# A change to a kernel

A Trainium2 kernel in raw Bass for eight cores. Each change is traced through the code before it is run; then its result is given, and at the end why.

## The inputs

The reference program's inputs, by name, type and shape, before any split over the cores:

~~~text
x: float32 [128, 64, 512]
cond_2048: float32 [128, 512]
L0_cond_coupling: float32 [512, 512]
L0_cond_bias: float32 [512]
L1_cond_W_emb: float32 [512, 1024]
L1_cond_b_emb: float32 [1024]
L1_cond_g_norm: float32 [512]
L1_cond_W_qkv: float32 [512, 1536]
L1_cond_g_q: float32 [32]
L1_cond_g_k: float32 [32]
L1_cond_W_out: float32 [512, 512]
~~~

## The kernel

This version passes the check below. Parts that the changes do not touch are left out, as marked.

~~~python
from contextlib import ExitStack
import numpy as np
import concourse.bass as bass
from concourse import mybir
F32 = mybir.dt.float32
F32R = mybir.dt.float32r
F16 = mybir.dt.float16
I32 = mybir.dt.int32
ALU = mybir.AluOpType
ACT = mybir.ActivationFunctionType
AX = mybir.AxisListType
CORES = 8
P = 128
DT, EPSILON, ALPHA, BETA, CLAMP = 0.01, 0.08, 0.7, 0.8, 20.0
HEADS, EPS = 16, 1e-6
STAGES = 4
P_SHIFT = ALPHA / BETA
def rk4_weights():
    q1, q2, q3, q4, p, drive = np.eye(6)
    half = 0.5 * DT
# ... lines 21 to 26 left out
    base = [
        q1 + half * (drive - p),
        q1 + half * (drive - p2),
        q1 + DT * (drive - p3),
        (q2 + 2 * q3 + q4 - q1) / 3.0 + DT / 6.0 * (drive - p4),
    ]
    step = [half, half, DT, DT / 6.0]
    return step, base, p_next
def fhn_attention_program():
    B, T, N = 16, 64, 512
    C = N // P
    CB = C * B
    HALF = CB // 2
    D = N // HEADS
    HG = P // D
    G = HEADS // HG
    HP = HEADS // 2
    TT = P // B
    TILES = T // TT
# ... lines 46 to 52 left out
    STEP, BASE, PNEXT = rk4_weights()
    Q1, Q2, Q3, Q4, PP, DR = range(6)
    STEP_IN = [STEP[3], STEP[0], STEP[1], STEP[2]]
    GAIN = [[float(BASE[s][i] * STEP_IN[i] / STEP[s]) for i in range(4)] for s in range(4)]
    PGAIN = [float(BASE[s][PP] / STEP[s]) for s in range(4)]
    QTOP = [float(PNEXT[i] * STEP_IN[i]) for i in range(4)]
    PTOP = float(PNEXT[PP])
# ... lines 60 to 77 left out
    out = nc.dram_tensor("out", (B, T, N), F32, kind="ExternalOutput").ap()
    x1_scratch = nc.dram_tensor("x1_scratch", (B, T, N), F32, kind="Internal").ap()
    v_scratch = nc.dram_tensor("v_scratch", (B, 2, T, N), F32, kind="Internal").ap()
    with ExitStack() as ctx:
        def sb(name, shape, dt=F32):
            return ctx.enter_context(nc.sbuf_tensor(name, shape, dt))
        def sem(name):
# ... lines 85 to 96 stand in the diff
        ps_S = psum[:, 2:4, :].rearrange("p a n -> p (a n)")
        ps_PT = psum[:, 4:6, :].rearrange("p a n -> p (a n)")
        ident = sb("ident", [P, P])
        ident_16 = sb("ident_16", [P, P], F16)
        ones = sb("ones", [P, P])
        minus_half = sb("minus_half", [P, 1])
        coup_f32 = sb("coup_f32", [P, C, N])
        coup_hi = sb("coup_hi", [P, C, N], F16)
        coup_lo = sb("coup_lo", [P, C, N], F16)
# ... lines 106 to 122 left out
        scale = sb("scale", [P, 1])
        unscale = sb("unscale", [P, 1])
        q_scale = sb("q_scale", [P, STAGES])
        sq_scale = sb("sq_scale", [P, STAGES])
        q_limit = sb("q_limit", [P, 2])
        p_limit = sb("p_limit", [P, 2])
# ... lines 129 to 135 stand in the diff
        tanh_first = sb("tanh_first", [P, C, B], F16)
# ... lines 137 to 152 stand in the diff
        x1_tile = [sb(f"x1_tile{k}", [P, C, B, TT]) for k in range(2)]
        x1_sq = sb("x1_sq", [P, C, P])
        x1_sq_sum = sb("x1_sq_sum", [P, P])
        mean_sq = sb("mean_sq", [P, 1])
# ... lines 157 to 161 left out
        x1_row = sb("x1_row", [P, N])
# ... lines 163 to 195 left out
        ident_zero, ident_ready, ones_ready, half_ready, zeros_ready = (
            sem(n) for n in ("ident_zero", "ident_ready", "ones_ready", "half_ready", "zeros_ready"))
        max_ready1, maxT_ready, row_max_ready, max_spread, scale_step, scale_ready, scalars_ready = (
            sem(n) for n in ("max_ready1", "maxT_ready", "row_max_ready", "max_spread", "scale_step", "scale_ready",
                             "scalars_ready"))
        coup_hi_ready, coup_lo_ready, bias_ready = sem("coup_hi_ready"), sem("coup_lo_ready"), sem("bias_ready")
        emb_done, emb_step, emb_ready = sem("emb_done"), sem("emb_step"), sem("emb_ready")
        wqkv_hi_ready, wqkv_lo_ready = sem("wqkv_hi_ready"), sem("wqkv_lo_ready")
        wout_hi_ready, wout_lo_ready = sem("wout_hi_ready"), sem("wout_lo_ready")
# ... lines 205 to 219 stand in the diff
        x1_turned, x1_row_ready, qkv_done, shift_rows_ready = (
            sem(n) for n in ("x1_turned", "x1_row_ready", "qkv_done", "shift_rows_ready"))
        qk_scaled, v_scaled, qk_row_ready, v_row_ready = (
            sem(n) for n in ("qk_scaled", "v_scaled", "qk_row_ready", "v_row_ready"))
        x1_stored, v_stored = sem("x1_stored"), sem("v_stored")
        qk_sq_ready, qk_sum_ready, head_eps_ready, head_rms_ready, qk_normed = (
            sem(n) for n in ("qk_sq_ready", "qk_sum_ready", "head_eps_ready", "head_rms_ready", "qk_normed"))
        qk_turned, QT_ready, KT_ready = sem("qk_turned"), sem("QT_ready"), sem("KT_ready")
        v_loaded, x1_loaded, y_stored = (
            [sem(f"{n}{k}") for k in range(2)] for n in ("v_loaded", "x1_loaded", "y_stored"))
        KT_diag_act, KT_diag_dve, S_ready, max_ready, shifted_ready, probs_ready = (
            sem(n) for n in ("KT_diag_act", "KT_diag_dve", "S_ready", "max_ready", "shifted_ready", "probs_ready"))
        sum_ready, rcp_ready, PT_ready, PT_copied, O_ready, o_ready, oT_ready = (
            sem(n) for n in ("sum_ready", "rcp_ready", "PT_ready", "PT_copied", "O_ready", "o_ready", "oT_ready"))
        oT_hi_ready, oT_lo_ready, Y_ready, Y_copied, resid_ready, y_ready = (
            sem(n) for n in ("oT_hi_ready", "oT_lo_ready", "Y_ready", "Y_copied", "resid_ready", "y_ready"))
        def x_wait(eng, t):
            eng.wait_ge(x_in[t * XCH // T], 16)
        def tanh_of(n):
            return tanh_f32[n % 2] if n % STAGES else tanh_step[n // STAGES % 2]
# ... lines 240 to 247 stand in the diff
            return x1_tile[tile % 2][:, :, :, :].rearrange("p c b t -> p c (b t)")
        def by_step(a):
            return a.rearrange("p (b t) -> p b t", t=TT)
        def to_steps(a):
            return a.unsqueeze(2).to_broadcast([P, B, TT])
        def one_in_two(a, e):
# ... lines 254 to 268 stand in the diff
        PART_PIECES = C * N // PIECE
        WQKV_AT, WOUT_AT = 5, 66
        GAINS_AT, DIAG_ZERO_AT = [54, 55], [169, 173]
        WQKV_LO_AT = [7 + k for k in range(len(QKV_PIECES))]
# ... lines 273 to 328 left out
        def _(pe):
            def background(slot):
                if EMB_AT <= slot < EMB_AT + 2 * C * C // EMB_PER_SLOT:
                    if slot == EMB_AT:
                        pe.wait_ge(wemb_in, 16)
                    for j in range(EMB_PER_SLOT):
                        chunk, k = divmod((slot - EMB_AT) * EMB_PER_SLOT + j, C)
                        to = (ps_shift, ps_gain)[chunk // C][:, chunk % C, :]
                        chunk = (chunk + C) % (2 * C)
                        mm = pe.matmul(to, wemb_f32[:, k, chunk * P:(chunk + 1) * P], cond_sb[:, k, :],
                                       start=(k == 0), stop=(k == C - 1))
                        if k == C - 1:
                            mm.then_inc(emb_done, 1)
                for tile, i in [(-1, slot - SHIFT_AT + QKV_AT)] + at(slot):
                    if tile >= 0 and i in SUMSQ_AT:
                        sum_squares(tile, [c for c in range(C) if SUMSQ_AT[c] == i])
                    if tile >= 0 and i == TURN_AT:
# ... lines 346 to 366 stand in the diff
                for g in groups:
                    if g == 0:
# ... lines 369 to 376 stand in the diff
            def project(run, lo, hi):
                tile = run - 1
                for j in range(lo // 2, (hi + 1) // 2):
                    part, r = divmod(j, PRODUCTS)
                    n0, n1 = (max(lo, 2 * j) - 2 * j) * N // 2, (min(hi, 2 * j + 2) - 2 * j) * N // 2
                    x_hi, x_lo = xg_hi[run % 2], xg_lo[run % 2]
                    a, w = ((x_hi, wqkv_hi), (x_hi, wqkv_lo), (x_lo, wqkv_hi))[r // C]
                    c = r % C
                    first = part == (1 if tile == LAST else 0)
                    if first and r < C:
                        pe.wait_ge(xg_hi_ready, C * run + c + 1)
                    if first and r >= 2 * C:
                        pe.wait_ge(xg_lo_ready, C * run + c + 1)
                    if r == 0:
                        if run == 0:
                            pe.wait_ge((emb_ready, emb_step, emb_step)[part], 1)
                            pe.wait_ge(wqkv_hi_ready, PART_PIECES * (part + 1))
                        elif run == 1:
# ... lines 395 to 419 stand in the diff
                    products(coup_hi, tanh_first, range(C), range(C), anew=True)
                    pe.wait_ge(ident_16_ready, 1)
                    sum_issued(tanh_first, anew=True)
                    pe.wait_ge(coup_lo_ready, C)
# ... lines 424 to 438 stand in the diff
            pe.wait_ge(row_max_ready, 1)
            pe.wait_ge(ones_ready, 1)
            pe.matmul(psum[:, 7, 0:1], ones[0:1, :], max_row[0:1, P:P + 1], start=True, stop=True).then_inc(max_spread, 1)
            for n in range(INST):
                couple(n)
                background(n)
            for slot in range(INST, INST + LASTS):
                background(slot)
# ... lines 447 to 453 stand in the diff
            project(LAST + 1, 4 * PRODUCTS, 6 * PRODUCTS)
            turn_qk(LAST, 1, range(G), ps_qkv[1])
            turn_qk(LAST, 0, range(G // 2), ps_qkv[0])
            pe.wait_ge(KT_ready, 2 * TILES)
            turn_qk(LAST, 0, range(G // 2, G), ps_qkv[1])
            def scores(i):
                pe.wait_ge(QT_ready, 2 * TILES)
                pe.wait_ge(KT_diag_act, i + 1)
                pe.wait_ge(KT_diag_dve, i + 1)
                for g in range(G):
                    if i and g % (G // 2) == 0:
                        pe.wait_ge(shifted_ready, 2 * i - 1 + g // (G // 2))
                    for b in range(2):
                        mm = pe.matmul(ps_S[b * T:(b + 1) * T, g * HG * T:(g + 1) * HG * T],
# ... lines 468 to 471 left out
            def transpose_probs(i):
                pe.wait_ge(probs_ready, 2 * i + 2)
                for hp in range(HP):
                    mm = pe.transpose(ps_PT[:, hp * P:(hp + 1) * P],
                                      probs[:, 2 * hp:2 * hp + 2, :].rearrange("p h k -> p (h k)"), ident[:, :])
                mm.then_inc(PT_ready, 1)
            def attend(i):
# ... lines 479 to 482 left out
                for hp in range(HP):
                    for b in range(2):
                        mm = pe.matmul(ps_O[i % 2][b * T:(b + 1) * T, hp * 2 * D:(hp + 1) * 2 * D],
# ... lines 486 to 488 left out
            def transpose_o(i):
# ... lines 490 to 492 left out
                for c in range(C):
                    mm = pe.transpose(ps_oT[:, c * P:(c + 1) * P], o_row[:, c * P:(c + 1) * P], ident[:, :])
                mm.then_inc(oT_ready, 1)
            def project_out(i, groups):
                for j in groups:
# ... lines 498 to 504 left out
                    for c in range(C):
                        mm = pe.matmul(ps_Y, a[:, c, :], w[:, c, :], start=(j == 0 and c == 0), stop=(j == 2 and c == C - 1))
# ... lines 507 to 527 left out
        def _(act):
            to_q = [act.alloc_register(f"to_q{s}") for s in range(STAGES)]
            to_sq = [act.alloc_register(f"to_sq{s}") for s in range(STAGES)]
            def background(slot):
                if WQKV_AT <= slot < WQKV_AT + len(QKV_PIECES):
                    c, j = QKV_PIECES[slot - WQKV_AT]
                    cols = slice(j * PIECE, (j + 1) * PIECE)
# ... lines 535 to 537 left out
                if WOUT_AT <= slot < WOUT_AT + len(OUT_PIECES):
                    c, j = OUT_PIECES[slot - WOUT_AT]
                    cols = slice(j * PIECE, (j + 1) * PIECE)
# ... lines 541 to 546 left out
                if slot in SHIFT_COPY_AT:
                    j = SHIFT_COPY_AT.index(slot)
                    part, half = divmod(j, 2)
# ... lines 550 to 552 left out
                for tile, i in at(slot):
                    for c in (c for c in range(C) if SQ_AT[c] == i):
                        act.wait_ge(x1_ready, TT * (tile + 1))
                        if tile:
                            act.wait_ge(sumsq_ready, tile)
                        act.activation(x1_sq[:, c, :], x1_flat(tile)[:, c, :], ACT.Square).then_inc(x1_sq_ready, 1)
                    for c in (c for c in range(C) if HI_AT[c] == i):
                        split_xg(tile, c)
                    if i in ROW_AT:
                        copy_x1_row(tile, ROW_AT.index(i))
# ... lines 563 to 571 stand in the diff
                        act.wait_ge(rms_col_ready, tile + 1)
                        if tile:
                            act.wait_ge(qk_turned, 2 * tile)
                        act.activation(qk_row[:, j * PIECE:(j + 1) * PIECE], ps_qkv[part][:, half * PIECE:(half + 1) * PIECE],
                                       ACT.Copy, scale=rms_col[:, 0:1]).then_inc(qk_scaled, 1)
                    if i in V_COPY_AT:
                        e = V_COPY_AT.index(i)
# ... lines 579 to 590 left out
            def keep_qk(tile, part, bank, halves=range(2)):
                steps = slice(tile * TT, (tile + 1) * TT)
                act.wait_ge(qk_turned, 2 * tile + (part if tile < LAST else 1 - part) + 1)
                if tile == 0:
                    act.wait_ge(gqk_ready, 1)
                    act.wait_ge(wqkv_lo_ready, len(QKV_PIECES))
                for k in halves:
                    turned = bank[:, k * PIECE:(k + 1) * PIECE].rearrange("p (g b t) -> p g b t", g=G // 2, t=TT)
                    for g in range(G // 2):
                        if part == 0:
                            o = act.activation(QT_parts[k][:, g, :, steps], turned[:, g, :, :], ACT.Copy, scale=gqk_col[:, 0:1])
                        else:
                            o = act.activation(KT[:, k * G // 2 + g, :, steps], turned[:, g, :, :], ACT.Copy)
                    o.then_inc((QT_ready, KT_ready)[part], 1)
            def split_xg(tile, c):
                act.wait_ge(xg_ready, C * tile + c + 1)
                if tile:
                    act.wait_ge(qkv_done, 3 * tile)
                act.activation(xg_hi[(tile + 1) % 2][:, c, :], xg[:, c, :], ACT.Copy).then_inc(xg_hi_ready, 1)
            def copy_x1_row(tile, half):
                cols = slice(half * PIECE, (half + 1) * PIECE)
# ... lines 612 to 628 stand in the diff
                    act.wait_ge(moved_ready, t - 1)
                for h in range(2):
                    half = slice(h * HALF, (h + 1) * HALF)
                    act.wait_ge(input_ready, 2 * n + h + 1)
                    act.activation(tanh_of(n)[:, half], stage_in(n)[:, half], ACT.Tanh, scale=to_q[s]).then_inc(tanh_f32_ready, 1)
            act.wait_ge(scale_ready, 1)
            for c in range(C):
                act.activation(coup_hi[:, c, :], coup_f32[:, c, :], ACT.Copy, scale=scale[:, 0:1]).then_inc(coup_hi_ready, 1)
            act.wait_ge(scalars_ready, 1)
            for n in range(INST):
                t, s = divmod(n, STAGES)
                if t == 0:
# ... lines 641 to 651 stand in the diff
                    act.wait_ge(zeros_ready, 3)
                    act.wait_ge(KT_ready, 2 * TILES)
                if i >= 2:
                    act.wait_ge(S_ready, 2 * i - 2)
                for h in range(HG // 2):
                    r = slice(h * D, (h + 1) * D)
                    o = act.activation(KT_diag[i % 2][r, :, :, h, :], KT[r, :, 2 * i:2 * i + 2, :], ACT.Copy)
# ... lines 659 to 714 left out
        def _(dve):
            stt = dve.scalar_tensor_tensor
            def mean_square(tile):
# ... lines 718 to 724 stand in the diff
                if tile:
                    dve.wait_ge(head_eps_ready, 4 * (tile - 1) + j + 1)
                dve.tensor_reduce(head_sum[:, heads], qk_sq[:, j % 2, :].rearrange("p (h d) -> p h d", d=D), AX.X, ALU.add).then_inc(qk_sum_ready, 1)
            def background(slot):
                if slot in GS_AT:
                    scale_and_shift(GS_AT.index(slot))
                if slot in GAINS_AT:
                    head_gains(GAINS_AT.index(slot))
                for tile, i in at(slot):
                    if i == MEAN_AT:
                        mean_square(tile)
                    for j in (j for j in range(4) if HEAD_SUM_AT[j] == i):
                        sum_heads(tile, j)
# ... lines 738 to 752 left out
            def last_tile():
# ... lines 754 to 768 left out
                for k, part in enumerate((1, 0)):
                    cols = slice(part * N, (part + 1) * N)
# ... lines 771 to 791 left out
            def scale_and_shift(step):
                cols = lambda a: a.unsqueeze(2).to_broadcast([P, C, B])
# ... lines 794 to 802 left out
            def head_gains(step):
                if step == 0:
                    dve.wait_ge(gcols_in, 16 * 2 * HG)
                    dve.tensor_tensor(gqk_col[:, :], gq_col[:, :], gk_col[:, :], ALU.mult).then_inc(gqk_step, 1)
                else:
                    dve.wait_ge(gqk_step, 1)
                    dve.tensor_scalar(gqk_col[:, :], gqk_col[:, :], float(D) * float(D) ** -0.5, None, ALU.mult).then_inc(gqk_ready, 1)
            def gather(n, h):
# ... lines 811 to 840 stand in the diff
                if n == 0:
# ... lines 842 to 913 stand in the diff
                tanh_change(n, 1)
                find_own(n)
                add_to_p(t, 3)
                find_known(n)
                clip_p(t)
            def find_scale():
# ... lines 920 to 934 left out
                then(dve.tensor_copy(exponent[:, :], psum[:, 7, 0:1]))
                then(dve.tensor_scalar(bits(exponent), bits(exponent), 0xFF * one, None, ALU.bitwise_and))
                then(dve.tensor_scalar(bits(exponent), bits(exponent), float((127 - 30) * one), float((127 + 50) * one), ALU.max, ALU.min))
                dve.tensor_scalar(bits(scale), bits(exponent), -1.0, float((127 + 14 + 127) * one), ALU.mult, ALU.add).then_inc(scale_ready, 1)
                then(dve.tensor_scalar(bits(unscale), bits(exponent), float(-14 * one), None, ALU.add))
                dve.wait_ge(scale_ready, 1)
                dve.wait_ge(cond_in, 16)
                flat = cond_sb[:, :, :].rearrange("p c b -> p (c b)")
# ... lines 943 to 948 stand in the diff
                    dve.wait_ge(coup_hi_ready, c + 1)
                    stt(coup_lo[:, c, :], coup_f32[:, c, :], scale[:, 0:1], coup_hi[:, c, :], ALU.mult, ALU.subtract).then_inc(coup_lo_ready, 1)
            find_scale()
            for n in range(INST):
                (stage0, stage1, stage2, stage3)[n % STAGES](n // STAGES)
                gather(n, 0)
                gather(n, 1)
            clip_q(T)
# ... lines 957 to 986 left out
            def split_oT(i):
                dve.wait_ge(oT_hi_ready, i + 1)
                flat = "p c n -> p (c n)"
# ... lines 990 to 1022 left out
        def _(pool):
# ... lines 1024 to 1029 left out
            def add_drive0(t):
                pool.wait_ge(drive_ready, t + 1)
                pool.wait_ge(p_ready, t + 1)
                pool.tensor_tensor(pd_part[:, 0, :], drive[:, :], p_state[:, :], ALU.subtract).then_inc(pd_ready, 1)
            def find_moved(t):
                pool.wait_ge(tanh_f32_ready, 2 * STAGES * t + 2)
                if t >= 2:
                    pool.wait_ge(moved_used, t - 1)
                pool.tensor_tensor(tanh_moved[:, :, :].rearrange("p c b -> p (c b)"), tanh_step[t % 2][:, :],
                                   tanh_step[(t - 1) % 2][:, :], ALU.subtract).then_inc(moved_ready, 1)
            def add_drive(t):
# ... lines 1041 to 1049 stand in the diff
                pool.tensor_scalar(head_eps[:, h], head_sum[:, h], D * EPS, None, ALU.add).then_inc(head_eps_ready, pieces)
                pool.wait_ge(head_eps_ready, done + pieces)
                if done >= 4:
                    pool.wait_ge(qk_normed, done - 4 + pieces)
# ... lines 1054 to 1067 left out
            def background(slot):
                for hi, lo, f32, pieces, slots, hi_ready, lo_ready in (
                        (wqkv_hi, wqkv_lo, wqkv_f32, QKV_PIECES, WQKV_LO_AT, wqkv_hi_ready, wqkv_lo_ready),
                        (wout_hi, wout_lo, wout_f32, OUT_PIECES, WOUT_LO_AT, wout_hi_ready, wout_lo_ready)):
                    for k in (k for k in range(len(pieces)) if slots[k] == slot):
                        c, j = pieces[k]
                        cols = slice(j * PIECE, (j + 1) * PIECE)
# ... lines 1075 to 1086 left out
                for tile, i in at(slot):
# ... lines 1088 to 1101 left out
                    for j in (j for j in range(4) if QK_ADD_AT[j] == i):
                        cols = slice(j * PIECE, (j + 1) * PIECE)
# ... lines 1104 to 1194 left out
    for core in range(CORES):
        own = slice(core * b, (core + 1) * b)
# ... lines 1197 to 1203 left out
~~~

## The check

Each version is built for the chip and then run in the instruction-level simulator with its race detector on. The run must end, and the outputs must be finite and agree with the reference within bounds. A version can fail by a data race, a semaphore race, a deadlock, NaN or inf, wrong values, a read of memory that it has not written, or a refusal by the build. The simulator fills memory that was never written with NaN and refuses most reads of bytes that still belong to an earlier tile. The race detector takes semaphore waits and drains, with what follows from them, as order. Queue order serves between TensorE's matmuls and transposes, except in the row-tile case below; on another engine it does not order a compute instruction's write after an earlier compute instruction's read, whatever the distance. It also counts as data races, when nothing orders them, two engines on one PSUM bank and 32-partition quadrant, reads included; two matmuls from different row tiles of one tiling mode into one bank and quadrant; and two Pool instructions in which different Q7 cores both read or both write the same 16 partitions, the cores being counted from each operand's start partition. A wait on an engine's compute instruction covers its earlier compute instructions. Most reads of SBUF or PSUM bytes last written under another tensor's name are refused, padding included.

## Change 1, to the kernel above

~~~diff
--- before.py
+++ after.py
@@ -85,12 +85,15 @@
             return ctx.enter_context(nc.semaphore(name))
         psum = ctx.enter_context(nc.psum_tensor("psum", [P, 8, 512], F32))
         ps_couple = [psum[:, 2 * h, 0:HALF] for h in range(2)]
-        ps_issued = psum[:, 1, 0:CB]
-        ps_turn = psum[:, 3, :]
+        ps_issued = psum[:, 4, 0:CB]
+        ps_sq = psum[:, 3, 0:CB]
+        ps_own_use = psum[:, 1, :].rearrange("p (k x) -> p k x", x=CB)
+        q1, p_sum, own0 = (ps_own_use[:, k, :] for k in range(3))
+        base = ps_own_use[:, 3:3 + STAGES, :]
         def ps_chunk(chunk):
             return psum[:, 2 * (chunk // 2), (chunk % 2) * B:(chunk % 2 + 1) * B]
-        ps_tile = psum[:, 4, :]
-        ps_sumsq = psum[:, 4, 0:1]
+        ps_tile = [psum[:, 4 if tile == TILES - 1 else 6, :] for tile in range(TILES)]
+        ps_sumsq = [a[:, 0:1] for a in ps_tile]
         ps_qkv = [psum[:, 5 + n, :] for n in range(3)]
         ps_shift, ps_gain = (psum[:, 5 + n, 0:CB].rearrange("p (c b) -> p c b", b=B) for n in range(2))
         ps_O, ps_oT, ps_Y = [psum[:, 0, :], psum[:, 6, :]], psum[:, 1, :], psum[:, 7, :]
@@ -129,7 +132,6 @@
         x_all = sb("x_all", [P, T, CB])
         cond_sb = sb("cond_sb", [P, C, B])
         q_first = sb("q_first", [P, CB])
-        q1 = sb("q1", [P, CB])
         stage_out = [sb(f"stage_out{s}", [P, CB]) for s in range(STAGES)]
         tanh_step = [sb(f"tanh_step{k}", [P, CB]) for k in range(2)]
         tanh_f32 = [sb(f"tanh_f32{k}", [P, CB]) for k in range(2)]
@@ -137,16 +139,15 @@
         tanh_moved = sb("tanh_moved", [P, C, B], F16)
         tanh_delta = sb("tanh_delta", [P, C, B], F16)
         p_state = sb("p_state", [P, CB])
-        p_sum = sb("p_sum", [P, CB])
-        q_sq = sb("q_sq", [P, CB])
         x_scaled = sb("x_scaled", [P, CB])
         drive = sb("drive", [P, CB])
         sq_limit = sb("sq_limit", [P, 1])
         p_part = sb("p_part", [P, STAGES, CB])
         pd_part = sb("pd_part", [P, STAGES, CB])
-        q1_part = sb("q1_part", [P, STAGES, CB])
-        base = sb("base", [P, STAGES, CB])
         own = sb("own", [P, CB])
+        q1_copy = sb("q1_copy", [P, CB])
+        base0 = sb("base0", [P, CB])
+        p_first = sb("p_first", [P, CB])
         known = [sb(f"known{k}", [P, CB]) for k in range(2)]
         gs = sb("gs", [P, C, B])
         shift = sb("shift", [P, C, B])
@@ -205,15 +206,13 @@
         gqk_ready, gqk_step = sem("gqk_ready"), sem("gqk_step")
         input_ready, tanh_f32_ready, tanh_first_ready, delta_ready, coupled = (
             sem(n) for n in ("input_ready", "tanh_f32_ready", "tanh_first_ready", "delta_ready", "coupled"))
-        issued_summed, moved_ready, moved_used, ident_16_ready = (
-            sem(n) for n in ("issued_summed", "moved_ready", "moved_used", "ident_16_ready"))
+        moved_ready, moved_used, ident_16_ready = (sem(n) for n in ("moved_ready", "moved_used", "ident_16_ready"))
         sq_ready, own_ready, base_ready, known_ready = (
             sem(n) for n in ("sq_ready", "own_ready", "base_ready", "known_ready"))
         q1_ready, p_ready, p_part_ready, p_sum_first, p_sum_step = (
             sem(n) for n in ("q1_ready", "p_ready", "p_part_ready", "p_sum_first", "p_sum_step"))
-        x_scaled_ready, drive_ready, pd_ready, q1_part_ready = (
-            sem(n) for n in ("x_scaled_ready", "drive_ready", "pd_ready", "q1_part_ready"))
-        base23_ready, base3_step = sem("base23_ready"), sem("base3_step")
+        x_scaled_ready, drive_ready, pd_ready = (sem(n) for n in ("x_scaled_ready", "drive_ready", "pd_ready"))
+        base2_step, base3_step, q1_copied = sem("base2_step"), sem("base3_step"), sem("q1_copied")
         x1_ready, x1_sq_ready, x1_sq_summed, sumsq_ready, mean_ready, rms_col_ready = (
             sem(n) for n in ("x1_ready", "x1_sq_ready", "x1_sq_summed", "sumsq_ready", "mean_ready", "rms_col_ready"))
         xg_ready, xg_hi_ready, xg_lo_ready = sem("xg_ready"), sem("xg_hi_ready"), sem("xg_lo_ready")
@@ -240,8 +239,8 @@
         def stage_in(n):
             return q_first if n == 0 else stage_out[(n - 1) % STAGES]
         LAST = TILES - 1
-        def halves_before(d):
-            return sum(PRODUCT_HALVES[slot % 4] for slot in range(d))
+        def halves_before(d, tile):
+            return min(sum((SHIFT_HALVES if tile < 0 else PRODUCT_HALVES)[slot % 4] for slot in range(d)), 2 * 3 * PRODUCTS)
         def at(slot):
             return [(tile, slot - SLOTS * (tile + 1)) for tile in range(LAST) if 0 <= slot - SLOTS * (tile + 1) < LASTS]
         def x1_flat(tile):
@@ -254,15 +253,15 @@
             return a.rearrange("p (h e d) -> p h e d", e=2, d=D)[:, :, e, :]
         SQ_AT, SUMSQ_AT, MEAN_AT, RMS_AT, TURN_AT, ROW_AT = [2, 2, 3, 3], [4, 5, 5, 5], 6, 7, 7, [9, 10]
         XG_AT, HI_AT, LO_AT = [2, 3, 4, 4], [3, 5, 5, 6], [5, 6, 7, 7]
-        QKV_AT, PRODUCT_HALVES, MOVED_STAGE = 8, [4, 4, 2, 4], 3
+        QKV_AT, PRODUCT_HALVES, SHIFT_HALVES, MOVED_STAGE = 8, [3, 3, 2, 3], [4, 4, 2, 4], 3
         PRODUCTS = 3 * C
-        QK_COPY_AT, V_COPY_AT = [15, 16, 22, 23], [29, 30]
-        QK_ADD_AT, V_ADD_AT = [16, 17, 23, 24], [31, 32]
-        HEAD_SQ_AT, HEAD_SUM_AT, HEAD_ROOT_AT, HEAD_NORM_AT = [18, 19, 25, 26], [20, 24, 28, 32], [21, 25, 29, 33], [22, 27, 30, 35]
-        QT_AT, KT_AT, QT_COPY_AT, KT_COPY_AT = [29, 29, 31, 31], [37, 37, 39, 39], 32, 40
-        LASTS = KT_COPY_AT + 1
+        QK_COPY_AT, V_COPY_AT = [17, 18, 26, 27], [34, 35]
+        QK_ADD_AT, V_ADD_AT = [18, 19, 27, 28], [36, 37]
+        HEAD_SQ_AT, HEAD_SUM_AT, HEAD_ROOT_AT, HEAD_NORM_AT = [20, 21, 28, 29], [21, 22, 29, 30], [22, 23, 30, 31], [24, 25, 32, 33]
+        QT_AT, KT_AT, QT_COPY_AT, KT_COPY_AT = [27, 27, 28, 28], [34, 34, 35, 35], 29, 36
+        LASTS = V_ADD_AT[1] + 1
         EMB_AT, EMB_PER_SLOT, GS_AT, SHIFT_HI_AT, SHIFT_LO_AT, SHIFT_AT = 1, 2, [12, 17, 18], [14, 15, 16, 17], [15, 17, 19, 21], 20
-        SHIFT_COPY_AT = [27, 28, 34, 35, 44, 45]
+        SHIFT_COPY_AT = [27, 28, 34, 35, 42, 43]
         PIECE = 256
         QKV_PIECES = [(c, j) for j in range(3 * N // PIECE) for c in range(C)]
         OUT_PIECES = [(c, j) for j in range(N // PIECE) for c in range(C)]
@@ -346,21 +345,21 @@
                         turn(tile)
                     for part, slots in ((0, QT_AT), (1, KT_AT)):
                         if tile >= 0 and i in slots:
-                            turn_qk(tile, part, [g for g in range(G) if slots[g] == i], ps_turn)
-                    if QKV_AT <= i and halves_before(i - QKV_AT) < 2 * 3 * PRODUCTS:
-                        project(tile + 1, halves_before(i - QKV_AT), min(halves_before(i - QKV_AT + 1), 2 * 3 * PRODUCTS))
+                            turn_qk(tile, part, [g for g in range(G) if slots[g] == i], ps_qkv[0])
+                    if QKV_AT <= i and halves_before(i - QKV_AT, tile) < 2 * 3 * PRODUCTS:
+                        project(tile + 1, halves_before(i - QKV_AT, tile), halves_before(i - QKV_AT + 1, tile))
             def sum_squares(tile, chunks):
                 if tile:
                     pe.wait_ge(x1_row_ready, 2 * tile)
                 for c in chunks:
                     pe.wait_ge(x1_sq_ready, C * tile + c + 1)
-                    mm = pe.matmul(ps_sumsq, x1_sq[:, c, :], ones[:, 0:1], start=(c == 0), stop=(c == C - 1))
+                    mm = pe.matmul(ps_sumsq[tile], x1_sq[:, c, :], ones[:, 0:1], start=(c == 0), stop=(c == C - 1))
                     if c == C - 1:
                         mm.then_inc(sumsq_ready, 1)
             def turn(tile):
                 pe.wait_ge(mean_ready, tile + 1)
                 for c in range(C):
-                    mm = pe.transpose(ps_tile[:, c * P:(c + 1) * P], x1_flat(tile)[:, c, :], ident[:, :])
+                    mm = pe.transpose(ps_tile[tile][:, c * P:(c + 1) * P], x1_flat(tile)[:, c, :], ident[:, :])
                     if c == C - 1:
                         mm.then_inc(x1_turned, 1)
             def turn_qk(tile, part, groups, bank):
@@ -369,8 +368,6 @@
                         pe.wait_ge(qk_normed, 4 * tile + 2 * (part if tile < LAST else 1 - part) + 2)
                         if part and tile < LAST:
                             pe.wait_ge(QT_ready, 2 * tile + 2)
-                        if part == 0 and 0 < tile < LAST:
-                            pe.wait_ge(KT_ready, 2 * tile)
                     mm = pe.transpose(bank[:, g * P:(g + 1) * P], qk_row[:, part * N + g * P:part * N + (g + 1) * P], ident[:, :])
                     if g == G - 1:
                         mm.then_inc(qk_turned, 1)
@@ -395,25 +392,28 @@
                             pe.wait_ge(shift_rows_ready, 2 * (part + 1))
                         elif part < 2:
                             pe.wait_ge(qk_scaled, len(QK_COPY_AT) * (tile - 1) + 2 * (part + 1))
+                            if part == 0:
+                                pe.wait_ge(KT_ready, 2 * tile)
                         else:
                             pe.wait_ge(v_scaled, 2 * tile)
                     if run == 0 and r == C:
                         pe.wait_ge(wqkv_lo_ready, PART_PIECES * (part + 1))
                     mm = pe.matmul(ps_qkv[part][:, n0:n1], a[:, c, :], w[:, c, part * N + n0:part * N + n1],
-                                   start=(r == 0), stop=(r == PRODUCTS - 1))
+                                   start=(r == 0 and n0 == 0), stop=(r == PRODUCTS - 1 and n1 == N), skip_group_check=True)
                     if r == PRODUCTS - 1 and n1 == N:
                         mm.then_inc(qkv_done, 1)
             def couple(n):
                 first, second = range(2), range(2, C)
-                def products(w, x, ks, chunks, anew=False):
+                def products(w, x, ks, chunks, after=None, anew=False):
                     for k in ks:
                         for chunk in chunks:
                             mm = pe.matmul(ps_chunk(chunk), w[:, k, chunk * P:(chunk + 1) * P], x[:, k, :],
                                            start=(anew and k == 0 and chunk % 2 == 0), stop=(k == C - 1), skip_group_check=True)
+                            if after and k == ks[0] and chunk == chunks[0]:
+                                mm._wait_ge(*after)
                     return mm
                 def sum_issued(x, anew=False):
-                    return pe.matmul(ps_issued, ident_16[:, :], x[:, :, :].rearrange("p c b -> p (c b)"),
-                                     start=anew, stop=True, skip_group_check=True)
+                    pe.matmul(ps_issued, ident_16[:, :], x[:, :, :].rearrange("p c b -> p (c b)"), start=anew, stop=True, skip_group_check=True)
                 if n == 0:
                     pe.wait_ge(tanh_first_ready, 1)
                     pe.wait_ge(coup_hi_ready, C)
@@ -424,15 +424,12 @@
                     products(coup_lo, tanh_first, range(C), range(C))
                 pe.wait_ge(input_ready, 2 * n + 2)
                 if n % STAGES == MOVED_STAGE and n > STAGES:
-                    pe.wait_ge(moved_ready, n // STAGES)
-                    products(coup_lo, tanh_moved, range(C), range(C)).then_inc(moved_used, 1)
-                pe.wait_ge(delta_ready, 2 * n + 1)
-                products(coup_hi, tanh_delta, first, first)
-                products(coup_hi, tanh_delta, first, second)
-                pe.wait_ge(delta_ready, 2 * n + 2)
+                    products(coup_lo, tanh_moved, range(C), range(C), after=(moved_ready, n // STAGES)).then_inc(moved_used, 1)
+                products(coup_hi, tanh_delta, first, first, after=(delta_ready, 2 * n + 1))
+                products(coup_hi, tanh_delta, first, second, after=(delta_ready, 2 * n + 2))
                 products(coup_hi, tanh_delta, second, first).then_inc(coupled, 1)
+                sum_issued(tanh_delta)
                 products(coup_hi, tanh_delta, second, second).then_inc(coupled, 1)
-                sum_issued(tanh_delta).then_inc(issued_summed, 1)
             pe.wait_ge(ident_ready, 1)
             pe.wait_ge(max_ready1, C + 1)
             pe.transpose(psum[0:1, 6, 0:P], coup_max[:, C:C + 1], ident[:, :]).then_inc(maxT_ready, 1)
@@ -447,7 +444,7 @@
             project(LAST + 1, 2 * PRODUCTS, 2 * (PRODUCTS + C))
             pe.wait_ge(x1_row_ready, 2 * LAST)
             pe.wait_ge(x1_sq_summed, 1)
-            pe.matmul(ps_sumsq, x1_sq_sum[:, :], ones[:, 0:1], start=True, stop=True).then_inc(sumsq_ready, 1)
+            pe.matmul(ps_sumsq[LAST], x1_sq_sum[:, :], ones[:, 0:1], start=True, stop=True).then_inc(sumsq_ready, 1)
             project(LAST + 1, 2 * (PRODUCTS + C), 4 * PRODUCTS)
             project(LAST + 1, 0, 2 * PRODUCTS)
             turn(LAST)
@@ -563,9 +560,9 @@
                     for j in (j for j in range(4) if HEAD_SQ_AT[j] == i):
                         square_heads(tile, j)
                     if i == QT_COPY_AT:
-                        keep_qk(tile, 0, ps_turn)
+                        keep_qk(tile, 0, ps_qkv[0])
                     if i == KT_COPY_AT:
-                        keep_qk(tile, 1, ps_turn)
+                        keep_qk(tile, 1, ps_qkv[0])
                     for j in (j for j in range(4) if QK_COPY_AT[j] == i):
                         part, half = divmod(j, 2)
                         act.wait_ge(qkv_done, 3 * (tile + 1) + part + 1)
@@ -612,17 +609,13 @@
                 act.wait_ge(x1_turned, tile + 1)
                 if tile:
                     act.wait_ge(x1_stored, 16 * tile)
-                act.activation(x1_row[:, cols], ps_tile[:, cols], ACT.Copy).then_inc(x1_row_ready, 1)
+                act.activation(x1_row[:, cols], ps_tile[tile][:, cols], ACT.Copy).then_inc(x1_row_ready, 1)
             def split_p(t):
                 act.wait_ge(p_ready, t + 1)
                 for s in range(1, STAGES):
                     act.activation(p_part[:, s, :], p_state[:, :], ACT.Copy, scale=PGAIN[s]).then_inc(p_part_ready, 1)
-            def split_q1(t):
-                act.wait_ge(q1_ready, t + 1)
-                for s in range(2, STAGES):
-                    act.activation(q1_part[:, s, :], q1[:, :], ACT.Copy, scale=GAIN[s][0]).then_inc(q1_part_ready, 1)
             def start_p(t):
-                act.activation(p_sum[:, :], p_state[:, :], ACT.Copy, scale=PTOP).then_inc(p_sum_first, 1)
+                act.activation(p_first[:, :], p_state[:, :], ACT.Copy, scale=PTOP).then_inc(p_sum_first, 1)
             def tanh(n):
                 t, s = divmod(n, STAGES)
                 if s == 0 and t >= 2:
@@ -641,11 +634,10 @@
                     act.reg_load(to_q[s], q_scale[0:1, s:s + 1].bitcast(I32))
                     act.reg_load(to_sq[s], sq_scale[0:1, s:s + 1].bitcast(I32))
                 tanh(n)
-                act.activation(q_sq[:, :], stage_in(n)[:, :], ACT.Square, scale=to_sq[s]).then_inc(sq_ready, 1)
+                act.activation(ps_sq, stage_in(n)[:, :], ACT.Square, scale=to_sq[s]).then_inc(sq_ready, 1)
                 if s == 0:
                     split_p(t)
                     start_p(t)
-                    split_q1(t)
                 background(n)
             def spread_KT(i):
                 if i == 0:
@@ -718,7 +710,7 @@
                 dve.wait_ge(sumsq_ready, tile + 1)
                 if tile:
                     dve.wait_ge(rms_col_ready, tile)
-                dve.tensor_scalar(mean_sq[:, :], ps_sumsq, 1.0 / N, EPS, ALU.mult, ALU.add).then_inc(mean_ready, 1)
+                dve.tensor_scalar(mean_sq[:, :], ps_sumsq[tile], 1.0 / N, EPS, ALU.mult, ALU.add).then_inc(mean_ready, 1)
             def sum_heads(tile, j):
                 heads = slice(j * HEADS // 2, (j + 1) * HEADS // 2)
                 dve.wait_ge(qk_sq_ready, 4 * tile + j + 1)
@@ -811,30 +803,30 @@
                 half = slice(h * HALF, (h + 1) * HALF)
                 if h == 0:
                     dve.wait_ge(known_ready, n + 1)
-                dve.wait_ge(coupled, 2 * n + h + 1)
-                dve.tensor_tensor(stage_out[n % STAGES][:, half], ps_couple[h], known[n % 2][:, half], ALU.add).then_inc(input_ready, 1)
-            def clip_q(t):
-                dve.wait_ge(input_ready, 2 * STAGES * t + 2)
-                dve.tensor_scalar(q1[:, :], stage_out[STAGES - 1][:, :], q_limit[:, 0:1], q_limit[:, 1:2],
-                                  ALU.min, ALU.max).then_inc(q1_ready, 1)
+                dve.tensor_tensor(stage_out[n % STAGES][:, half], ps_couple[h], known[n % 2][:, half],
+                                  ALU.add)._wait_ge(coupled, 2 * n + h + 1).then_inc(input_ready, 1)
+            def clip_q(t, to=None):
+                dst, done = (q1, q1_ready) if to is None else to
+                dve.tensor_scalar(dst[:, :], stage_out[STAGES - 1][:, :], q_limit[:, 0:1], q_limit[:, 1:2], ALU.min,
+                                  ALU.max)._wait_ge(input_ready, 2 * STAGES * t + 2).then_inc(done, 1)
             def add_x1(t):
                 tile, k = divmod(t, TT)
-                dve.wait_ge(q1_ready, t + 2)
                 if k == 0 and tile >= 2:
                     dve.wait_ge(x1_turned, tile - 1)
                     dve.wait_ge(x1_sq_ready, C * (tile - 1))
                     dve.wait_ge(xg_ready, C * (tile - 1))
                 stt(x1_tile[tile % 2][:, :, :, k], q1[:, :].rearrange("p (c b) -> p c b", b=B), q_scale[:, 0:1],
-                    x_all[:, t, :].rearrange("p (c b) -> p c b", b=B), ALU.mult, ALU.add).then_inc(x1_ready, 1)
+                    x_all[:, t, :].rearrange("p (c b) -> p c b", b=B), ALU.mult, ALU.add)._wait_ge(q1_ready, t + 2).then_inc(x1_ready, 1)
             def add_to(dst, src, weight, other):
                 return stt(dst, src, weight, other, ALU.mult, ALU.add)
             def add_to_p(t, s):
                 if s == 0:
-                    dve.wait_ge(p_sum_first, t + 1)
+                    dve.wait_ge(q1_ready, t + 1)
+                    add_to(p_sum[:, :], q1[:, :], QTOP[0], p_first[:, :])._wait_ge(p_sum_first, t + 1).then_inc(p_sum_step, 1)
                 else:
-                    dve.wait_ge(p_sum_step, STAGES * t + s)
-                src = q1 if s == 0 else stage_out[s - 1]
-                add_to(p_sum[:, :], src[:, :], QTOP[s], p_sum[:, :]).then_inc(p_sum_step, 1)
+                    dve.wait_ge(input_ready, 2 * (STAGES * t + s) + 2)
+                    add_to(p_sum[:, :], stage_out[s - 1][:, :], QTOP[s],
+                           p_sum[:, :])._wait_ge(p_sum_step, STAGES * t + s).then_inc(p_sum_step, 1)
             def tanh_change(n, h):
                 chunks, half = slice(2 * h, 2 * h + 2), slice(h * HALF, (h + 1) * HALF)
                 by_chunk = lambda a: a.rearrange("p (c b) -> p c b", b=B)
@@ -842,72 +834,66 @@
                     dve.wait_ge(tanh_first_ready, 1)
                     issued = tanh_first[:, chunks, :]
                 else:
-                    if h == 0:
-                        dve.wait_ge(issued_summed, n)
                     issued = by_chunk(ps_issued[:, half])
-                dve.wait_ge(tanh_f32_ready, 2 * n + h + 1)
-                dve.tensor_tensor(tanh_delta[:, chunks, :], by_chunk(tanh_of(n)[:, half]), issued, ALU.subtract).then_inc(delta_ready, 1)
+                dve.tensor_tensor(tanh_delta[:, chunks, :], by_chunk(tanh_of(n)[:, half]), issued,
+                                  ALU.subtract)._wait_ge(tanh_f32_ready, 2 * n + h + 1).then_inc(delta_ready, 1)
+            def find_own(n):
+                stt(own[:, :], ps_sq, -GAIN[n % STAGES][n % STAGES], stage_in(n)[:, :], ALU.add,
+                    ALU.mult)._wait_ge(sq_ready, n + 1).then_inc(own_ready, 1)
             def find_known(n):
                 dve.wait_ge(base_ready, n + 1)
-                dve.wait_ge(own_ready, n + 1)
-                dve.tensor_tensor(known[n % 2][:, :], base[:, n % STAGES, :], own[:, :], ALU.subtract).then_inc(known_ready, 1)
-            def find_own(n):
-                t, s = divmod(n, STAGES)
-                dve.wait_ge(sq_ready, n + 1)
-                if s == 0:
-                    dve.wait_ge(q1_ready, t + 1)
-                    if t == 0:
-                        dve.wait_ge(scalars_ready, 6)
-                    stt(own[:, :], q_sq[:, :], sq_limit[:, 0:1], q1[:, :], ALU.min, ALU.mult).then_inc(own_ready, 1)
-                else:
-                    stt(own[:, :], q_sq[:, :], -GAIN[s][s], stage_out[s - 1][:, :], ALU.add, ALU.mult).then_inc(own_ready, 1)
+                dve.tensor_tensor(known[n % 2][:, :], base[:, n % STAGES, :], own[:, :],
+                                  ALU.subtract)._wait_ge(own_ready, n + 1).then_inc(known_ready, 1)
             def clip_p(t):
-                dve.wait_ge(p_sum_step, STAGES * (t + 1))
-                dve.tensor_scalar(p_state[:, :], p_sum[:, :], p_limit[:, 0:1], p_limit[:, 1:2], ALU.min, ALU.max).then_inc(p_ready, 1)
+                dve.tensor_scalar(p_state[:, :], p_sum[:, :], p_limit[:, 0:1], p_limit[:, 1:2], ALU.min,
+                                  ALU.max)._wait_ge(p_sum_step, STAGES * (t + 1)).then_inc(p_ready, 1)
             def stage0(t):
                 n = STAGES * t
-                background(n)
                 if t:
                     clip_q(t)
+                    clip_q(t, (q1_copy, q1_copied))
                 else:
                     dve.wait_ge(tanh_f32_ready, 2)
                     dve.tensor_copy(tanh_first[:, :, :].rearrange("p c b -> p (c b)"), tanh_of(0)[:, :]).then_inc(tanh_first_ready, 1)
+                background(n)
                 tanh_change(n, 0)
                 tanh_change(n, 1)
-                dve.wait_ge(pd_ready, 2 * t + 1)
                 dve.wait_ge(q1_ready, t + 1)
-                add_to(base[:, 0, :], q1[:, :], GAIN[0][0], pd_part[:, 0, :]).then_inc(base_ready, 1)
-                find_own(n)
-                find_known(n)
+                add_to(base0[:, :], q1[:, :], GAIN[0][0], pd_part[:, 0, :])._wait_ge(pd_ready, 2 * t + 1).then_inc(base_ready, 1)
+                dve.wait_ge(q1_copied, t + 1)
+                if t == 0:
+                    dve.wait_ge(scalars_ready, 6)
+                stt(own0[:, :], ps_sq, sq_limit[:, 0:1], q1_copy[:, :], ALU.min, ALU.mult)._wait_ge(sq_ready, n + 1).then_inc(own_ready, 1)
+                dve.wait_ge(base_ready, n + 1)
+                dve.tensor_tensor(known[n % 2][:, :], base0[:, :], own0[:, :], ALU.subtract)._wait_ge(own_ready, n + 1).then_inc(known_ready, 1)
             def stage1(t):
                 n = STAGES * t + 1
                 if t:
                     add_x1(t - 1)
-                add_to_p(t, 0)
                 background(n)
                 tanh_change(n, 0)
                 tanh_change(n, 1)
                 find_own(n)
-                dve.wait_ge(pd_ready, 2 * t + 2)
-                add_to(base[:, 1, :], q1[:, :], GAIN[1][0], pd_part[:, 1, :]).then_inc(base_ready, 1)
+                add_to(base[:, 1, :], q1[:, :], GAIN[1][0], pd_part[:, 1, :])._wait_ge(pd_ready, 2 * t + 2).then_inc(base_ready, 1)
+                add_to_p(t, 0)
                 find_known(n)
+                add_to(base[:, 2, :], q1[:, :], GAIN[2][0], pd_part[:, 2, :]).then_inc(base2_step, 1)
             def stage2(t):
                 n = STAGES * t + 2
                 dve.wait_ge(input_ready, 2 * n)
-                dve.wait_ge(base23_ready, t + 1)
-                add_to(base[:, 2, :], stage_out[0][:, :], GAIN[2][1], base[:, 2, :]).then_inc(base_ready, 1)
+                add_to(base[:, 2, :], stage_out[0][:, :], GAIN[2][1], base[:, 2, :])._wait_ge(base2_step, t + 1).then_inc(base_ready, 1)
                 add_to_p(t, 1)
                 background(n)
                 tanh_change(n, 0)
                 tanh_change(n, 1)
                 find_own(n)
-                add_to(base[:, 3, :], stage_out[0][:, :], GAIN[3][1], base[:, 3, :]).then_inc(base3_step, 1)
+                add_to(base[:, 3, :], q1[:, :], GAIN[3][0], pd_part[:, 3, :]).then_inc(base3_step, 1)
                 find_known(n)
+                add_to(base[:, 3, :], stage_out[0][:, :], GAIN[3][1], base[:, 3, :])._wait_ge(base3_step, 2 * t + 1).then_inc(base3_step, 1)
             def stage3(t):
                 n = STAGES * t + 3
                 dve.wait_ge(input_ready, 2 * n)
-                dve.wait_ge(base3_step, t + 1)
-                add_to(base[:, 3, :], stage_out[1][:, :], GAIN[3][2], base[:, 3, :]).then_inc(base_ready, 1)
+                add_to(base[:, 3, :], stage_out[1][:, :], GAIN[3][2], base[:, 3, :])._wait_ge(base3_step, 2 * t + 2).then_inc(base_ready, 1)
                 add_to_p(t, 2)
                 background(n)
                 tanh_change(n, 0)
@@ -943,6 +929,7 @@
                 dve.tensor_scalar(p_state[:, :], flat, -P_SHIFT, scale[:, 0:1], ALU.add, ALU.mult).then_inc(p_ready, 1)
                 dve.tensor_scalar(q_first[:, :], flat, scale[:, 0:1], 1.0 / STEP_IN[0], ALU.mult, ALU.mult).then_inc(input_ready, 2)
                 dve.tensor_scalar(q1[:, :], flat, scale[:, 0:1], 1.0 / STEP_IN[0], ALU.mult, ALU.mult).then_inc(q1_ready, 1)
+                dve.tensor_scalar(q1_copy[:, :], flat, scale[:, 0:1], 1.0 / STEP_IN[0], ALU.mult, ALU.mult).then_inc(q1_copied, 1)
                 dve.wait_ge(cols_in, 48)
                 dve.tensor_scalar(bias_s[:, :], bias_col[:, :], -P_SHIFT, scale[:, 0:1], ALU.add, ALU.mult).then_inc(bias_ready, 1)
                 for c in range(C):
@@ -1041,9 +1028,6 @@
                 pool.wait_ge(p_part_ready, 3 * t + 3)
                 pool.tensor_tensor(pd_part[:, 1:STAGES, :], p_part[:, 1:STAGES, :],
                                    drive[:, :].unsqueeze(1).to_broadcast([P, STAGES - 1, CB]), ALU.add).then_inc(pd_ready, 1)
-                pool.wait_ge(pd_ready, 2 * t + 2)
-                pool.wait_ge(q1_part_ready, 2 * t + 2)
-                pool.tensor_tensor(base[:, 2:STAGES, :], q1_part[:, 2:STAGES, :], pd_part[:, 2:STAGES, :], ALU.add).then_inc(base23_ready, 1)
             def head_roots(done, first, heads, pieces):
                 h = slice(first, first + heads)
                 pool.wait_ge(qk_sum_ready, done + pieces)
~~~

### Trace

1. Hunks in order.
- PSUM map: `ps_issued` moves from bank 1 to bank 4. `ps_sq` is new in bank 3, and `ps_turn` goes. Bank 1 takes `q1`, `p_sum`, `own0` and four `base` rows, 7 × 64 = 448 of 512 columns. `ps_tile` and `ps_sumsq` are in bank 6, or bank 4 for the last tile.
- SBUF: several tensors go; `q1_copy`, `base0` and `p_first` come.
- Semaphores: `issued_summed`, `q1_part_ready` and `base23_ready` go; `base2_step` and `q1_copied` come.
- Schedule tables: `PRODUCT_HALVES` becomes [3,3,2,3] for tiles, the Q/K/V slots move, and `LASTS` becomes 38.
- PE: Q/K turns use bank 5; `project` gets a new start rule; waits are attached to matmuls; `sum_issued` moves before the last products.
- ACT: `Square` writes PSUM, `start_p` writes `p_first`, and `split_q1` goes.
- DVE: attached waits; base rows 2 and 3 are built here.
- Pool: the base addition and its two waits go.

2. Is every new DVE operand legal? At most one tensor input may be in PSUM; the Trainium skill (PSUM) says a second reads as zeros. `own0` takes `ps_sq` with `q1_copy` (SBUF). Stage 0 `known` takes `base0` (SBUF) with `own0`. The first `p_sum` takes `q1` with `p_first` (SBUF). `base[:, 1, :]` takes `q1` with `pd_part`. Later base steps take `q1` with `pd_part`, or `stage_out` with `base`. `find_own` takes `ps_sq` with `stage_in`. `add_x1` takes `q1` with `x_all`. None has two. The outputs are fp32, and no printed Pool line touches bank 1.

3. Does `start=(r == 0 and n0 == 0)` keep sums right? Halves before tile slots run 0,3,6,8,11. Slot d=8 covers 22..25, so half 24 (part 1, r=0, columns 0:256) starts bank 6, and d=9 writes columns 256:512 without start. The first start cleared the bits of the whole bank, so the second half overwrites. A start on each half would have erased the first half's bits.

4. Bank 6 now serves `ps_tile` and part 1. For the shift run, part 1 covers halves 24..48: slot 27 (d=7) to slot 33 (46→50). ACT copies it in slots 34 and 35. Tile 0's first sum is in slot 32+4=36. Does anything order that copy before it? `sum_squares` for c=0 waits only for a square from slot 34. However, `couple(36)` waits `delta_ready` 73 and 74, which DVE raises after `tanh_f32_ready` of n=36, and ACT issues that tanh after `background(35)`. The copy is covered.

5. Within a tile, the row copies read bank 6 at i=9 and 10, and part 1 begins at i=16. The same tanh-to-delta chain places the copies first. Part 1 ends at d=17, i=25; copies are at 26 and 27; the next tile's sum is at i=36. `turn` waits `mean_ready`, so DVE's read of column 0 precedes it.

6. Bank 5: part 0 ends at i=16 and is copied at 17 and 18. QT turns at 27 and 28 wait `qk_normed`, which follows those copies. QT copy is at 29; KT turns at 34 and 35 wait `QT_ready`; KT copy is at 36. The next part 0, at i=40, waits `KT_ready` at `2 * tile`, and each tile adds two. The deleted wait has a replacement. Part 2 ends at i=33 (69→72), and V copies are at 34 and 35. The head chain, 20 square, 21 sum, 22 root, 24 normalise, has no visible same-slot cycle.

7. `issued_summed` is gone: can `tanh_change(n,0)` read bank 4 too early? Its own wait leads only to the first `coupled` increment, which precedes `sum_issued(n-1)`. DVE has, however, already met `coupled` 2n on `gather(n-1, 1)`, and that increment is on products issued after `sum_issued`. PE matmuls complete in program order, as the Trainium skill (TensorE) states, so the sum has landed. That wait also protects `tanh_delta` from rewriting. In the other direction, `sum_issued(n)` follows `delta_ready` 2n+2. Bank 4 is used by the last tile only after the couple loop, so its accumulation bits survive.

8. Bank 3: ACT rewrites `ps_sq` for n+1 after `tanh(n+1)` waits both halves of `input_ready`, raised by `gather(n)`, which follows DVE's read. The DVE read waits `sq_ready` n+1. Banks 0 and 2 keep their `coupled` and `input_ready` order.

9. DVE rewrites need waits, not queue order. `clip_q(t)` waits 8t+2. Initially `input_ready` is 2, and `gather(4t-1)` makes it 2(4t-1)+4=8t+2, so all older DVE reads of `q1`, `q1_copy`, `base` and `own0` are covered. Counts: `q1_ready` starts at 1 and is t+1 after `clip_q(t)`; `q1_copied` likewise. `base2_step` t+1 is one per step; `base3_step` is two per step, with waits 2t+1 and 2t+2. At t=63 these are 127 and 128, and final `clip_q(64)` waits 514, reached by `gather(255)`.

10. `p_first`: ACT rewrites it after `p_ready` t+2, which follows DVE's read. `p_sum(t+1,0)` waits `p_sum_first` t+2, itself after `clip_p(t)`. `known[n % 2]` is rewritten after the tanh wait, which covers `gather(n-1)` and hence `gather(n-2)`. `pd_part` row 3 is now read in stage 2; Pool rewrites it after `p_part_ready`, which follows `p_ready` t+2 from stage 3.

11. Pool lost a self-wait, `pd_ready` 2t+2. Does a later write of `drive` depend on it for its earlier reads? The writer of `drive` and the Pool loop order are left out. DVE's waits on `pd_ready` in stage 1 feed any Pool wait on later tanh or `p_ready`, but the place of the drive write relative to those cannot be seen. This stays a residual doubt, not a finding.

12. The tail: `LASTS`=38 reaches V addition at i=37 and KT copy at i=36. Part 0 of the last run waits `KT_ready` 14, and part 2 waits `v_scaled`. `ps_oT` (bank 1) and `ps_S` (banks 2 and 3) come after the final x1 work.

13. No printed fault remains. The riskiest access is DVE's bank 4 read without `issued_summed`, closed by `._wait_ge(coupled, 2 * n + h + 1)` on the preceding gather. The forecast is a pass, with a data race on the unseen Pool lines as the main alternative.

Verdict before the run: it passes the check (chance of passing: 77 in 100).

### Result

The version passed the check. It also gave the right result on a Trainium2 chip.

## Why change 1 passed

A near version failed with a data race:

~~~text
PsumBankConflict: PSUM bank conflict (core 0): DVE READ(psum) and the earlier PE WRITE(psum) both use PSUM bank 2, partitions 0-31, and nothing orders them: the earlier instruction is PE instruction #182 and engine DVE is only synchronized with PE instructions through #164.
Prior Instruction I-358 :  PE Matmult out=[dt.float32@psum_set+1040:[[4096, 128], [1, 16]]] in=[dt.float16@tanh_moved_set+48:[[64, 128], [1, 16]], dt.float16@coup_lo_set+1920:[[2048, 128], [1, 128]]] start_tensor_calc=False stop_tensor_calc=True tile_size=(128, 128) tile_position=(0, 0)  update:S[moved_used]++1
[cut]
~~~

From that version to this one (the hunks that bear on the fault; 10 others are left out):

~~~diff
--- before.py
+++ after.py
@@ -86,5 +86,5 @@
         psum = ctx.enter_context(nc.psum_tensor("psum", [P, 8, 512], F32))
         ps_couple = [psum[:, 2 * h, 0:HALF] for h in range(2)]
-        ps_issued = psum[:, 2, HALF:HALF + CB]
+        ps_issued = psum[:, 4, 0:CB]
         ps_sq = psum[:, 3, 0:CB]
         ps_own_use = psum[:, 1, :].rearrange("p (k x) -> p k x", x=CB)
@@ -93,6 +93,6 @@
         def ps_chunk(chunk):
             return psum[:, 2 * (chunk // 2), (chunk % 2) * B:(chunk % 2 + 1) * B]
-        ps_tile = psum[:, 4, :]
-        ps_sumsq = psum[:, 4, 0:1]
+        ps_tile = [psum[:, 4 if tile == TILES - 1 else 6, :] for tile in range(TILES)]
+        ps_sumsq = [a[:, 0:1] for a in ps_tile]
         ps_qkv = [psum[:, 5 + n, :] for n in range(3)]
         ps_shift, ps_gain = (psum[:, 5 + n, 0:CB].rearrange("p (c b) -> p c b", b=B) for n in range(2))
@@ -413,6 +413,6 @@
                                 mm._wait_ge(*after)
                     return mm
-                def sum_issued(x):
-                    pe.matmul(ps_issued, ident_16[:, :], x[:, :, :].rearrange("p c b -> p (c b)"), start=False, stop=True, skip_group_check=True)
+                def sum_issued(x, anew=False):
+                    pe.matmul(ps_issued, ident_16[:, :], x[:, :, :].rearrange("p c b -> p (c b)"), start=anew, stop=True, skip_group_check=True)
                 if n == 0:
                     pe.wait_ge(tanh_first_ready, 1)
@@ -420,5 +420,5 @@
                     products(coup_hi, tanh_first, range(C), range(C), anew=True)
                     pe.wait_ge(ident_16_ready, 1)
-                    sum_issued(tanh_first)
+                    sum_issued(tanh_first, anew=True)
                     pe.wait_ge(coup_lo_ready, C)
                     products(coup_lo, tanh_first, range(C), range(C))
~~~

The easiest place to break was DVE's read of `ps_issued` in `tanh_change`, now that `issued_summed` is gone. Two directions need order.

Earlier PE write: `gather(n-1, 1)` waits `coupled` 2n. That increment is on `products(coup_hi, tanh_delta, second, second)`, issued after `sum_issued(tanh_delta)`. By the Trainium skill (TensorE), matmuls complete in program order.

Later PE write: `sum_issued(n)` comes after the products that wait `(delta_ready, 2 * n + 2)`, which DVE raises once both reads are done.

The moved products have no such wait. At `n % STAGES == MOVED_STAGE and n > STAGES` (first n = 7) they wait only `input_ready` and `moved_ready`, so they may run beside `tanh_change`. They write banks 0 and 2. The near version had `ps_issued = psum[:, 2, HALF:HALF + CB]`: other columns than `ps_couple[1]`, but the same bank. Its message names that matmul: `tanh_moved`, psum column 1040 = bank 2 column 16, `update:S[moved_used]++1`. The line of the DVE read is cut; `gather`, the other DVE reader of that bank in the loop, waits for a `coupled` count past those products, which leaves `tanh_change`.

The deciding line is `ps_issued = psum[:, 4, 0:CB]`. The rule, that two engines on one bank and quadrant conflict whatever the columns, is in the check and the Trainium skill (PSUM).

Bank 4 is free for it because `ps_tile` goes to bank 6 until the last tile.

The trace in hindsight. Step 7 decided it: it orders bank 4 both ways, by `coupled` 2n and by `delta_ready` 2n+2. It did not mention the moved products, the only PE writes in `couple` after n = 0 not held by `delta_ready` of the same n, so the reason for avoiding bank 2 was missed. Step 13's closing line covers only the earlier PE write.

Recounted and right: 448 columns, halves 22..25 at d=8, part 1 ending at i=25, `clip_q(64)` at 514.

Steps 4 to 6 rest on a value of 32 for `SLOTS`, whose definition is left out. Step 11's doubt over Pool's writer of `drive` rested on left-out lines; the pass settles it for the detector.

To carry over. When a PSUM accumulator read by DVE is moved, list every PE write to the new bank, other columns included, and find the wait that orders each against that read, particularly products issued before DVE's own signal.
